# A change to a kernel

A Trainium2 kernel in raw Bass. Each change is traced through the code before it is run; then its result is given, and at the end why.

## The inputs

The reference program's inputs, by name, type and shape:

~~~text
L0_attn_x: float32 [4, 1024, 512]
L0_attn_qkv_w: float32 [1536, 512]
L0_attn_qkv_norm_w: float32 [512]
L0_attn_proj_w: float32 [512, 512]
L0_attn_proj_norm_w: float32 [512]
L0_attn_norm_w: float32 [512]
L0_attn_s: float32 [16]
L0_ffn_w_gate: float32 [2048, 512]
L0_ffn_w_up: float32 [2048, 512]
L0_ffn_w_down: float32 [512, 2048]
~~~

## The kernel

This version passes the check below. Parts that the changes do not touch are left out, as marked.

~~~python
import numpy as np
import concourse.bass as bass
from concourse import mybir
F32, F16, U32, I32 = mybir.dt.float32, mybir.dt.float16, mybir.dt.uint32, mybir.dt.int32
ALU = mybir.AluOpType
ACT = mybir.ActivationFunctionType
AX = mybir.AxisListType
P = 128
D = 512
KT = D // P
HEADS, HD = 16, 32
HPG = P // HD
GROUPS = HEADS // HPG
BATCH, SEQ = 4, 1024
TOK = BATCH * SEQ
BLK = 512
TPB = BLK // P
BPB = SEQ // BLK
NBLK = TOK // BLK
HALF = 2 * P
HID = 2048
HT = HID // P
NQ = 4
HPQ = HT // NQ
STEPS = 2 * GROUPS
SMALL = 280
LN_EPS, RMS_EPS, OUT_EPS = 1e-5, float(np.finfo(np.float32).eps), 1e-6
MAGIC = 1.5 * 2.0 ** 23
LEAST = 1e-12
X_SCALE = 2.0 ** 10
H_SCALE = 2.0 ** 9
QKV_SCALE = 2.0 ** -4
SCORE_SCALE = 2.0 ** -20
QL_SCALE = 2.0 ** -24
OUT_UNIT = 2.0 ** 32
class Count:
    def __init__(self, nc, name, per, before=0):
        self.sem, self.per, self.before = nc.alloc_semaphore(name), per, before
    def at(self, blk, k):
        if isinstance(blk, int):
            return self.before + self.per * blk + k
        return blk * self.per + (self.before + k)
def attention(fill, inner, head):
    f = lambda n: [x for x in (next(fill, None) for _ in range(n)) if x]
    seq = [("Q", 0), ("K", 0), ("V", 0), ("V", 1)] + f(head)
    for s in range(STEPS):
        after, last = s == GROUPS, s + 1 == STEPS
        a, b, c, d, n = inner(s)
        seq += [("SC", s, 0)] + f(a) + [("KT", s)] + [("NR", 0)] * after + [("ST", 0)] * last + f(b)
        seq += [("KV", s), ("O", s, 0)] + [("XN", 0)] * last + [("SC", s, 1)]
        if not last:
            seq += [("Q", s + 1), ("K", s + 1)]
        seq += [("ZT", 0)] * after + f(c) + [("PJ", 0), ("ZT", 1)] * after + f(d) + [("O", s, 1)]
        seq += [("PJ", 1)] * after
        if s + 1 == GROUPS:
            seq += [("V", 2), ("NA", 0), ("V", 3), ("NA", 1)]
        seq += f(n)
    seq += [("TX", 0), ("TX", 1), ("NA", 2), *f(1), ("NA", 3), *f(1), ("NR", 1), ("TH", 0), ("TH", 1), *f(1),
            ("ZT", 2), ("ST", 1), *f(1), ("PJ", 2), ("ZT", 3), ("XN", 1), *f(1), ("TX", 2), ("TX", 3), ("PJ", 3), *f(1),
            ("TH", 2), ("TH", 3)]
    return seq + list(fill)
DVE_KINDS = ("Q", "K", "V", "KT", "KV", "SC", "O", "ZT", "PJ", "D", "TX", "TH", "NA", "NR", "ST", "XN", "U", "WA", "WT", "RD",
             "HX", "FT", "QN", "SS", "SO", "HD", "WN")
def halves_late(seq):
    out, kept = [], []
    def needs(it, low):
        if it[0] == "U" or low[0] == "SL" and it[0] == "SC" or low == ("SL", *it[1:]):
            return True
        return low[0] == "UL" and it[0] == "D" and low[1] < HPQ * (it[1] + 1)
    for it in seq:
        for low in [x for x in kept if needs(it, x)]:
            out.append(low)
            kept.remove(low)
        out.append(it)
        if it[0] in DVE_KINDS and it[0] + str(it[-1]) != "O0":
            out, kept = out + kept, []
        kept += {"U": [("UL", it[1])], "SC": [("SL", *it[1:])]}.get(it[0], [])
    return out + kept
TILES = [[(kind, h) for h in range(HPQ * q, HPQ * (q + 1)) for kind in ("G", "U")] for q in range(NQ)]
DOWN = [[("D", q, c) for c in range(TPB)] for q in range(NQ)]
def mix(q):
    return [x for n in range(TPB) for x in (*TILES[q][2 * n:2 * n + 2], DOWN[q - 1][n])]
def schedule():
    last = STEPS - 1
    return halves_late(attention(iter(TILES[0] + mix(1) + mix(2) + TILES[3] + DOWN[2] + DOWN[3]),
                                 lambda s: (1, 1, 1, 1, int(s < last)), 2))
def first_schedule():
    quarters = lambda kind, n: [(kind, n, i) for i in range(4)]
    hidden = lambda n: [(kind, n, i) for i in range(4) for kind in ("WH", "WC")]
    at = {
        ("G", 0): [("EL", 0), ("S4", 0), *quarters("WA", 0), ("N4", 0), ("SA", 0), ("WT", 0), ("FX", 0), ("FX", 1),
                   *quarters("WA", 1), ("FX", 2), ("FX", 3), ("EM", 0), ("MS", 0), ("WT", 1), *hidden(0), ("WL", 2),
                   *hidden(1), ("WL", 3), ("SA", 1)],
        ("U", 0): [("QN", 0)],
        ("G", 1): [("SA", 2)],
        ("U", 1): [("SA", 3), *quarters("WA", 2), ("SS", 0)],
        ("G", 2): [("WT", 2), ("SO", 0), *quarters("WA", 3)],
        ("U", 2): [*hidden(2), ("RD", 0), ("WL", 4)],
        ("G", 3): [("WT", 3), ("UM", 0), ("RD", 1)],
        ("U", 3): [*hidden(3), ("UM", 1), ("WL", 5), ("RD", 2)],
        ("G", 4): [("HX", 0), ("HX", 1), ("RD", 3)],
        ("U", 4): [("HX", 2), ("HX", 3), *quarters("WA", 4)],
        ("G", 5): [("FT", 0), ("FT", 1), ("SA", 4)],
        ("U", 5): [("FT", 2), ("FT", 3)],
        ("G", 6): [("WT", 4), *hidden(4)[:2], ("SO", 1)],
        ("U", 6): [*hidden(4)[2:4], ("RD", 4), ("HD", 0), ("WN", 0)],
        ("G", 7): [*hidden(4)[4:6], *quarters("WA", 5)],
        ("U", 7): [*hidden(4)[6:], ("WL", 6)],
    }
    rest = ("-", 0)
    later = []
    for n in range(5, len(PIECES)):
        later += [*quarters("WA", n) * (n > 5), rest, rest, ("WT", n), rest, *hidden(n), ("WL", n + 2)]
    later = iter([x for x in later if x[1] < len(PIECES)])
    fill = iter(TILES[0] + TILES[1] + DOWN[0] + TILES[2] + DOWN[1] + TILES[3] + DOWN[2] + DOWN[3])
    seq = [next(fill) for _ in range(16)]
    out = [x for it in seq for x in at.pop(it, []) + [it]]
    for it in attention(fill, lambda s: (0, 1, 1, int(s == STEPS - 1), 1), 0):
        out.append(it)
        for unit in later:
            out.append(unit)
            if unit[0] not in ("WH", "WL"):
                break
    out = halves_late([it for it in out if it != rest])
    assert not at, at
    for q in range(NQ):
        for kind, it in (("gate", ("G", HPQ * q)), ("up", ("U", HPQ * q)), ("down", ("D", q, 0))):
            assert out.index(("WC", PIECES.index((kind, q)), 3)) < out.index(it), (kind, q)
    return out
PIECES = [("gate", 0), ("up", 0), ("gate", 1), ("up", 1), ("down", 0), ("gate", 2), ("up", 2), ("down", 1),
          ("gate", 3), ("up", 3), ("down", 2), ("down", 3)]
SEQUENCE = schedule()
SEQUENCE_0 = first_schedule()
POOL_TERNARY = 2
DVE_PIECES = 2
FIRST_HEADS = 3
FIRST = {"TX": "FX", "TH": "FT"}
N_SHARED = 4
def y_adds(blk):
    return [it for it in (SEQUENCE_0 if isinstance(blk, int) else SEQUENCE) if it[0] in ("D", "PJ")]
def pooled(blk):
    kinds = ("V", "Q", "K", "KT", "KV", "ZT", "PJ", "TX", "TH", "D", "FX", "FT", "WT", "SO")
    return [it for it in (SEQUENCE_0 if isinstance(blk, int) else SEQUENCE) if it[0] in kinds]
assert len(pooled(None)) % N_SHARED == 0
assert pooled(0)[-N_SHARED:] == pooled(None)[-N_SHARED:] and y_adds(0)[-N_SHARED:] == y_adds(None)[-N_SHARED:]
def build(nc, x, qkv_t, proj_t, gate_t, up_t, down_t, qn_w, on_w, pn_w, s_row, s_part, out):
    def sb(name, shape, dt):
        return nc.alloc_sbuf_tensor(name, shape, dt)
    wg = [sb(f"wg_{n}", [P, KT, HID], F16) for n in ("hi", "lo")]
    wu = [sb(f"wu_{n}", [P, KT, HID], F16) for n in ("hi", "lo")]
    wd = [sb(f"wd_{n}", [P, HT, D], F16) for n in ("hi", "lo")]
    wq = sb("wq", [P, KT, 3 * D], F16)
    wp = sb("wp", [P, KT, D], F16)
    stage = sb("stage", [P, 2, 4, 512], F32)
    arena = sb("arena", [P, 8192], F32)
    gated = [[arena[:, 2048 * b + 1024 * n:2048 * b + 1024 * (n + 1)].bitcast(F16)
              .rearrange("p (t n) -> p t n", t=HPQ) for n in range(2)] for b in range(2)]
    y = arena[:, 4096:6144].rearrange("p (c n) -> p c n", c=TPB)
    o = arena[:, 6144:7168].rearrange("p (c n) -> p c n", c=2)
    osq = arena[:, 7168:7680]
    z = [arena[:, 7680 + 256 * n:7936 + 256 * n].bitcast(F16).rearrange("p (k t) -> p k t", k=KT)
         for n in range(2)]
    xt = [sb(f"xt_{n}", [P, KT, BLK], F16) for n in ("hi", "lo")]
    ht = [sb(f"ht_{n}", [P, KT, BLK], F16) for n in ("hi", "lo")]
    xin = sb("xin", [P, 2, D], F32)
    v = [sb(f"v_{n}", [P, 2, D], F16) for n in ("hi", "lo")]
    q_parts = sb("q_parts", [P, 2, HALF], F16)
    k_parts = sb("k_parts", [P, 2, HALF], F16)
    q_stack, k_stack = (sb(n, [3 * HD, HPG, HALF], F16) for n in ("q_stack", "k_stack"))
    ql = sb("ql", [P, 2, HALF], F32)
    kl = sb("kl", [P, HALF], F32)
    kt = [k_parts[:, n, :] for n in range(2)]
    kvm = kl[:, :].rearrange("p (c t) -> p c t", c=2)
    state = sb("state", [P, 2, GROUPS, P], F32)
    state1 = sb("state1", [P, P], F32)
    sm = sb("sm", [P, HPG, P], F32)
    smp = [sb(f"sm_{n}", [P, HPG, P], F16) for n in ("hi", "lo")]
    sg = sb("sg", [P, BLK], F32)
    ramp_diff, ramp, ramp_back = sm[:, 2, :], sm[:, 3, :], sm[:, 0, :]
    first = kl[:, :]
    st6_0 = first[:, 0:24].rearrange("p (c n) -> p c n", c=TPB)
    mv_0 = first[:, 24:32].rearrange("p (c n) -> p c n", c=TPB)
    var_0 = first[:, 32:44].rearrange("p (a c) -> p a c", a=3)
    rs_0 = first[:, 44:52].rearrange("p (a c) -> p a c", a=2)
    mhalf_0 = first[:, 52:60]
    x_late = wd[0][:, 3 * HPQ:4 * HPQ, :].rearrange("p i n -> p (i n)").bitcast(F32).rearrange("p (c n) -> p c n", c=2)
    mask = sb("mask", [P, HEADS, P], F32)
    lam_q = sb("lam_q", [P, GROUPS, P], F32)
    lam_k = sb("lam_k", [P, GROUPS, P], F32)
    diag = sb("diag", [P, P], F32)
    qn_b = sb("qn_b", [P, D], F32)
    on2_b = sb("on2_b", [P, D], F32)
    op_b = sb("op_b", [P, D], F32)
    ident = sb("ident", [P, P], F32)
    small, used = sb("small", [P, SMALL], F32), [0]
    def table(*shape):
        start = used[0]
        used[0] += int(np.prod(shape))
        assert used[0] <= SMALL
        flat = small[:, start:used[0]]
        return flat if len(shape) == 1 else flat.rearrange("p (a b) -> p a b", a=shape[0])
    sr = table(HEADS)
    sp = table(GROUPS)
    head = table(4, HEADS)
    part = table(6, GROUPS)
    pm = table(16)
    pm4 = table(4)
    am = table(16)
    p2 = table(16)
    ip = table(16)
    ws = table(16)
    sgate = table(NQ)
    cu = table(NQ)
    cd = table(NQ)
    keep = table(2, NBLK)
    beta = table(16)
    st6 = table(2, 6)
    idle = table(1)
    mv = table(2, 2)
    var_ab = table(3, 2)
    rs = table(2, 2)
    mhalf = table(4)
    nrm = table(5, 2)
    banks = [nc.alloc_psum_tensor(f"bank{n}", [P, 512], F32) for n in range(8)]
    b_gate, b_up, b_sc, b_o = banks[0], banks[1], banks[2], banks[3]
    shared = banks[4:8]
    def bank_of(it, blk):
        order = pooled(blk)
        key = (FIRST[it[0]], it[1]) if ahead(blk) and it[0] in FIRST else it
        return shared[(order.index(key) - len(order)) % N_SHARED]
    def ahead(blk):
        return isinstance(blk, int) and blk < 0
    C = lambda name, per, before=0: Count(nc, name, per, before)
    pe = {k: C("pe_" + k, n, b) for k, n, b in (
        ("V", 4, 0), ("Q", 8, 0), ("K", 8, 0), ("KT", 8, 0), ("KV", 8, 0), ("SC", 16, 0), ("O", 16, 0),
        ("ZT", 4, 1), ("PJ", 4, 0), ("TX", 4, 4), ("TH", 4, 4), ("G", 16, 0), ("U", 16, 0), ("D", 16, 0))}
    ac = {k: C("act_" + k, n, b) for k, n, b in (
        ("V", 4, 0), ("Q", 8, 0), ("K", 8, 0), ("KT", 8, 0), ("SM", 16, 0), ("SQ", 4, 0), ("Z", 4, 0),
        ("TX", 4, 4), ("TH", 4, 4), ("SILU", 16, 1), ("GH", 16, 0))}
    ve = {k: C("dve_" + k, n, b) for k, n, b in (
        ("V", 4, 0), ("Q", 8, 1), ("K", 8, 1), ("KT", 8, 1), ("KVM", 8, 1), ("S1", 8, 0), ("S2", 8, 0),
        ("SM", 16, 1), ("SL", 16, 0), ("OUT", 8, 1), ("SUM", 4, 1), ("U", 2, 0), ("ZN", 4, 0), ("Z", 4, 1),
        ("Y", 20, 21), ("XN", 4, 4), ("H", 4, 4), ("TX", 4, 4), ("TH", 4, 4), ("VAR", 2, 0),
        ("GT", 16, 1), ("GL", 16, 1), ("CHAIN", 12, 0), ("KEEP", 1, 0), ("QL", 8, 0), ("KL", 8, 0))}
    po = {k: C("pool_" + k, n, b) for k, n, b in (("RS", 2, 0), ("R", 2, 0))}
    ld_x = [C(f"ld_x{n}", 32) for n in range(2)]
    ld_y, st_y = C("ld_y", 16), C("st_y", 64, 16)
    stacked = {k: C("stacked_" + k, 3 * 16 * STEPS) for k in ("Q", "K")}
    def sem(name):
        return nc.alloc_semaphore(name)
    ld_qn, ld_on, ld_first = sem("ld_qn"), sem("ld_on"), [sem(f"ld_first{c}") for c in range(TPB)]
    ld_tab, ld_proj = sem("ld_tab"), sem("ld_proj")
    ld_qkv = [sem(f"ld_qkv{n}") for n in range(KT)]
    ld_piece = [sem(f"ld_piece{n}") for n in range(2)]
    s_ident, s_pool, s_arg, s_exp, s_mask, s_tab = (sem(n) for n in (
        "ident", "pool_chain", "exponents", "exp", "masked", "tables"))
    s_pro, s_sum, s_tern, s_red, s_scale, s_whi, s_ones, s_abs, s_clip = (sem(n) for n in (
        "pro_chain", "beta_sum", "ternary", "piece_max", "piece_scale", "piece_hi",
        "beta_total", "beta_part", "clipped"))
    s_inverse, s_tern_pool, s_total = sem("beta_inverse"), sem("ternary_pool"), sem("beta_read")
    s_spread, s_allmax = sem("piece_max_spread"), sem("piece_max_read")
    s_var0, s_rs0 = sem("first_variance"), sem("first_scale")
    s_wlo = {"dve": sem("piece_lo_dve"), "pool": sem("piece_lo_pool")}
    dram = {"gate": gate_t, "up": up_t, "down": down_t}
    def slot(n):
        return stage[:, n % 2, :, :]
    def piece_parts(n, i):
        kind, q = PIECES[n]
        if kind == "down":
            return [w[:, HPQ * q + i, :] for w in wd]
        h = HPQ * q + i
        return [w[:, :, P * h:P * (h + 1)] for w in (wg if kind == "gate" else wu)]
    def piece_raw(n, i):
        return slot(n)[:, i, :] if PIECES[n][0] == "down" else slot(n)[:, :, P * i:P * (i + 1)]
    def cut(n, quarters=4):
        if n < DVE_PIECES:
            return s_wlo["dve"], 4 * n + quarters
        return s_wlo["pool"], 4 * (n - DVE_PIECES) + quarters
    def raw(c):
        if c < KT:
            w = wd[1 - c // 2][:, :, :].rearrange("p i n -> p (i n)").bitcast(F32)
            return w[:, 3 * D * (c % 2):3 * D * (c % 2 + 1)], wq[:, c, :]
        return arena[:, 6144:8192], wp[:, :, :].rearrange("p k n -> p (k n)")
    def x_tile(blk, c):
        return x_late[:, c % 2, :] if ahead(blk) and c >= 2 else xin[:, c % 2, :]
    def shared_free(it, blk):
        order = pooled(blk)
        key = (FIRST[it[0]], it[1]) if ahead(blk) and it[0] in FIRST else it
        n = order.index(key)
        wrapped = n < N_SHARED
        if wrapped and isinstance(blk, int):
            return None
        other = order[n - N_SHARED]
        kind, k = other[0], other[1] + 1
        if kind == "WT":
            return s_allmax, k
        if kind == "SO":
            return s_total, k
        if kind in ("FX", "FT"):
            cnt = ve["TX" if kind == "FX" else "TH"]
            return cnt.sem, cnt.at(-1, k)
        if kind in ("D", "PJ"):
            cnt, k = ve["Y"], y_adds(blk).index(other) + 1
        else:
            cnt = ve[{"ZT": "Z", "KV": "KVM"}.get(kind, kind)]
        return cnt.sem, cnt.at(blk, k - (cnt.per if wrapped else 0))
    def tensor_item(e, it, blk):
        kind = it[0]
        if kind in ("V", "Q", "K", "KT", "KV", "ZT", "PJ", "TX", "TH", "D"):
            free = shared_free(it, blk)
            if free:
                e.wait_ge(*free)
            bank = bank_of(it, blk)
        def products(dst, lhs, rhs, start=True, stop=True):
            for n, (a, b) in enumerate(zip(lhs, rhs)):
                last = e.matmul(dst, a, b, start=start and n == 0, stop=stop and n == len(lhs) - 1)
            return last
        if kind == "V":
            c = it[1]
            if c == 0 and isinstance(blk, int):
                e.wait_ge(s_tern, POOL_TERNARY)
                e.wait_ge(s_tern_pool, KT - POOL_TERNARY)
# ... lines 323 to 326 left out
        elif kind in ("Q", "K"):
            s = it[1]
            a, j = divmod(s, GROUPS)
            if (kind, s) == ("Q", 0) and isinstance(blk, int):
                e.wait_ge(s_tern, POOL_TERNARY)
                e.wait_ge(s_tern_pool, KT - POOL_TERNARY)
# ... lines 333 to 363 left out
        elif kind == "O":
# ... lines 365 to 374 left out
            for h in range(HPG):
                f = slice(P * j + HD * h, P * j + HD * (h + 1))
                last = products(b_o[:, P * c + HD * h:P * c + HD * (h + 1)],
                                [smp[0][:, h, :], smp[0][:, h, :], smp[1][:, h, :]],
                                [v[n][:, c, f] for n in (0, 1, 0)], start=False, stop=h == HPG - 1)
# ... lines 380 to 386 left out
        elif kind == "PJ":
            c = it[1]
            if c == 0 and isinstance(blk, int):
                e.wait_ge(s_tern_pool, KT + 1 - POOL_TERNARY)
            e.wait_ge(ve["Z"].sem, ve["Z"].at(blk, c + 1))
# ... lines 392 to 400 left out
        elif kind in ("G", "U"):
            h = it[1]
            if (kind, h) == ("G", 0):
                e.wait_ge(ve["TX"].sem, ve["TX"].at(blk, 0))
            if isinstance(blk, int):
                e.wait_ge(*cut(PIECES.index(("gate" if kind == "G" else "up", h // HPQ)), h % HPQ + 1))
            t = slice(P * h, P * (h + 1))
# ... lines 408 to 411 left out
        elif kind == "D":
            _, q, c = it
            e.wait_ge(ve["GL"].sem, ve["GL"].at(blk, HPQ * (q + 1)))
            if c == 0 and isinstance(blk, int):
                e.wait_ge(*cut(PIECES.index(("down", q))))
            g, t = gated[q % 2], slice(P * c, P * (c + 1))
            products(bank[:, :], [g[n][:, i, t] for i in range(HPQ) for n in (0, 0, 1)],
                     [wd[n][:, HPQ * q + i, :] for i in range(HPQ) for n in (0, 1, 0)]).then_inc(pe["D"].sem, 1)
    def scalar_item(e, it, blk):
# ... lines 421 to 424 left out
        elif kind in ("Q", "K"):
            parts = q_parts if kind == "Q" else k_parts
            e.wait_ge(pe[kind].sem, pe[kind].at(blk, it[1] + 1))
            if it[1] or not isinstance(blk, int):
                e.wait_ge(stacked[kind].sem, stacked[kind].at(blk, 48 * it[1]))
            e.activation(parts[:, 0, :], bank_of(it, blk)[:, 0:HALF], ACT.Copy, scale=QKV_SCALE).then_inc(ac[kind].sem, 1)
# ... lines 431 to 457 left out
            e.wait_ge(pe["G"].sem, pe["G"].at(blk, h + 1))
# ... lines 459 to 466 left out
    def vector_item(e, it, blk):
        kind = it[0]
        def lo(dst, src, scale, hi, ready, k):
            e.wait_ge(ready.sem, ready.at(blk, k))
            if scale == 1.0:
                return e.tensor_tensor(dst, src, hi, ALU.subtract)
            return e.scalar_tensor_tensor(out=dst, in0=src, scalar=scale, in1=hi, op0=ALU.mult, op1=ALU.subtract)
        def link(ins):
            chain[0] += 1
            ins.then_inc(ve["CHAIN"].sem, 1)
            e.wait_ge(ve["CHAIN"].sem, ve["CHAIN"].at(blk, chain[0]))
# ... lines 478 to 524 left out
        elif kind == "O":
# ... lines 526 to 530 left out
            e.wait_ge(pe["ZT"].sem, pe["ZT"].at(blk, 2 * a))
            if s == 0 and isinstance(blk, int):
                e.wait_ge(s_tern_pool, KT + 1 - POOL_TERNARY)
            e.tensor_tensor(o[:, :, P * j:P * (j + 1)].rearrange("p c (h d) -> p c h d", h=HPG),
                            b_o[:, 0:HALF].rearrange("p (c h d) -> p c h d", c=2, h=HPG),
                            head[:, 3, HPG * j:HPG * (j + 1)].unsqueeze(1).unsqueeze(3).to_broadcast([P, 2, HPG, HD]),
                            ALU.mult).then_inc(ve["OUT"].sem, 1)
        elif kind == "NA":
# ... lines 539 to 548 left out
                                   op0=ALU.mult, op1=ALU.add).then_inc(ve["U"].sem, 1)
# ... lines 550 to 604 left out
            e.wait_ge(pe["U"].sem, pe["U"].at(blk, h + 1))
# ... lines 606 to 613 left out
    def pool_item(e, it, blk):
        if it[0] == "ST":
            e.wait_ge(ve["VAR"].sem, ve["VAR"].at(blk, it[1] + 1))
            e.tensor_tensor(rs[:, :, :], var_ab[:, 0:2, :], mhalf[:, :].rearrange("p (a b) -> p a b", a=2), ALU.pow)\
                .then_inc(po["RS"].sem, 1)
        elif it[0] == "NR":
            e.wait_ge(ve["U"].sem, ve["U"].at(blk, it[1] + 1))
            e.tensor_tensor(nrm[:, 4, :], nrm[:, 3, :], mhalf[:, 0:2], ALU.pow).then_inc(po["R"].sem, 1)
    def rows(start, n):
        return slice(start, start + n) if isinstance(start, int) else bass.ds(start, n)
    def stack_item(e, it, blk):
        kind, s = it
        parts, stack, hi_at, lo_at = ((q_parts, q_stack, (0, 2), 1) if kind == "Q" else (k_parts, k_stack, (0, 1), 2))
        e.wait_ge(ac[kind].sem, ac[kind].at(blk, s + 1))
        for g in hi_at:
            e.dma_start(stack[HD * g:HD * (g + 1), :, :], parts[:, 0, :]).then_inc(stacked[kind].sem, 16)
        e.wait_ge(ve[kind + "L"].sem, ve[kind + "L"].at(blk, s + 1))
        e.dma_start(stack[HD * lo_at:HD * (lo_at + 1), :, :], parts[:, 1, :]).then_inc(stacked[kind].sem, 16)
    def load_x(e, blk, row, c):
        if ahead(blk):
            e.dma_start(x_tile(blk, c), x[rows(row + P * c, P), :]).then_inc(ld_first[c], 16)
            return
        e.wait_ge(pe["TH"].sem, pe["TH"].at(blk, c - 1))
        e.dma_start(xin[:, c % 2, :], x[rows(row + P * c, P), :]).then_inc(ld_x[c % 2].sem, 16)
    def blocks(e, body):
        body(0)
        with e.Fori(1, NBLK) as blk:
            body(blk)
    with nc.Block() as block:
        @block.sync
        def _(e):
# ... lines 645 to 647 left out
            def load_piece(n):
                kind, q = PIECES[n]
                if n >= 2:
                    e.wait_ge(*cut(n - 2))
                e.dma_start(slot(n), dram[kind][q, :, :, :]).then_inc(ld_piece[n % 2], 16)
# ... lines 653 to 661 left out
            def body(blk):
                row = (blk + 1) % NBLK * BLK
                adds = y_adds(blk)
                for it in SEQUENCE_0 if isinstance(blk, int) else SEQUENCE:
                    if it == ("V", 0):
                        e.wait_ge(st_y.sem, st_y.at(blk, 0))
# ... lines 668 to 685 left out
        def _(e):
            done = [0]
            def link(ins):
                done[0] += 1
                ins.then_inc(s_pool, 1)
                e.wait_ge(s_pool, done[0])
            e.memset(ident[:, :], 0.0).then_inc(s_ident, 1)
            e.wait_ge(s_ident, 1)
            e.affine_select(out=ident[:, :], in_=ident[:, :], compare_op=ALU.not_equal, fill=1.0, base=0,
                            pattern=[[-1, P]], channel_multiplier=1).then_inc(s_ident, 1)
            e.memset(mhalf[:, :], -0.5)
# ... lines 697 to 709 left out
            def mask_exponent(h):
                return e.tensor_scalar(mask[:, h, :], ramp_diff, head[:, 0, h:h + 1], head[:, 1, h:h + 1],
                                       ALU.mult, ALU.add)
            for h in range(FIRST_HEADS):
                mask_exponent(h)
            def first_item(it):
                kind, n = it[:2]
                if kind == "S4":
# ... lines 718 to 724 left out
                    for m in range(NBLK):
                        bound = 0.0 if m % BPB == 0 else float(np.finfo(np.float32).max)
                        e.memset(keep[:, 0, m:m + 1], -bound)
                        e.memset(keep[:, 1, m:m + 1], bound)
                elif kind == "RD" and n >= POOL_TERNARY:
                    w = raw(n)[0]
                    e.wait_ge(s_inverse, 1 if n < KT else 2)
# ... lines 732 to 734 left out
                elif kind == "MS":
                    e.wait_ge(s_exp, 2)
                    e.affine_select(out=mask[:, :, :], in_=mask[:, :, :], compare_op=ALU.is_ge, fill=0.0, base=0,
                                    pattern=[[0, HEADS], [1, P]], channel_multiplier=-1).then_inc(s_mask, 1)
                    e.tensor_scalar(lam_q[:, :, :], lam_q[:, :, :], QL_SCALE, 1.0, ALU.mult, ALU.mult)
# ... lines 740 to 747 left out
            def body(blk):
                for it in SEQUENCE_0 if isinstance(blk, int) else SEQUENCE:
                    first_item(it)
                    pool_item(e, it, blk)
            blocks(e, body)
        @block.scalar
        def _(e):
# ... lines 755 to 793 left out
            def body(blk):
                for it in SEQUENCE_0 if isinstance(blk, int) else SEQUENCE:
                    first_item(it)
                    scalar_item(e, it, blk)
            blocks(e, body)
        @block.tensor
        def _(e):
# ... lines 801 to 820 left out
            def body(blk):
                for it in SEQUENCE_0 if isinstance(blk, int) else SEQUENCE:
                    if it[0] in ("FX", "FT", "WT", "SO"):
                        first_item(it)
                    else:
                        tensor_item(e, it, blk)
            blocks(e, body)
        @block.vector
        def _(e):
            done = [0]
            def link(ins):
                done[0] += 1
                ins.then_inc(s_pro, 1)
                e.wait_ge(s_pro, done[0])
# ... lines 835 to 837 left out
            e.tensor_copy(diag[:, :].rearrange("p (h d) -> p h d", h=HPG),
                          pm4[:, :].unsqueeze(2).to_broadcast([P, HPG, HD]))
            for name in ("Q", "K", "KT", "KVM", "SM", "OUT", "SUM", "Z", "Y", "GT", "GL"):
                e.sem_inc(ve[name].sem, ve[name].before)
            def power(a, b):
                link(e.tensor_scalar(am[:, a:b], am[:, a:b], LEAST, None, ALU.max))
                link(e.tensor_scalar(p2[:, a:b].bitcast(U32), am[:, a:b].bitcast(U32), 0x7F800000, None, ALU.bitwise_and))
                link(e.reciprocal(ip[:, a:b], p2[:, a:b]))
            def first_item(it):
# ... lines 847 to 882 left out
                elif kind == "SO":
# ... lines 884 to 887 left out
                    e.reciprocal(beta[:, 4 + n:5 + n], beta[:, 2 + n:3 + n]).then_inc(s_inverse, 1)
                elif kind == "RD" and n < POOL_TERNARY:
                    w = raw(n)[0]
                    e.wait_ge(s_inverse, 1)
                    link(e.tensor_scalar(w, w, beta[:, 4:5], MAGIC, ALU.mult, ALU.add))
                    e.tensor_scalar(w, w, MAGIC + 1.0, MAGIC - 1.0, ALU.min, ALU.max).then_inc(s_clip, 1)
                elif kind == "HD":
                    link(e.tensor_scalar(beta[:, 6:7], beta[:, 2:3], p2[:, 12:13], 1.0 / H_SCALE, ALU.mult, ALU.mult))
                    link(e.tensor_scalar(beta[:, 7:8], beta[:, 6:7], beta[:, 6:7], OUT_UNIT * HD ** -0.5,
                                         ALU.mult, ALU.mult))
                    e.wait_ge(s_exp, 2)
                    link(e.tensor_scalar(head[:, 3, :], head[:, 2, :], beta[:, 6:7], beta[:, 7:8], ALU.mult, ALU.mult))
                    e.wait_ge(s_tab, 1)
                elif kind == "WN":
                    e.wait_ge(ld_on, 32)
                    link(e.tensor_reduce(am[:, 13:14], op_b[:, :], axis=AX.X, op=ALU.max, apply_absolute_value=True))
# ... lines 904 to 907 left out
                    link(e.tensor_scalar(beta[:, 8:9], beta[:, 3:4], p2[:, 13:14], 1.0 / H_SCALE, ALU.mult, ALU.mult))
                elif kind == "WA":
                    i = it[2]
                    e.wait_ge(ld_piece[n % 2], 16 * (n // 2 + 1))
# ... lines 912 to 938 left out
            def body(blk):
                chain[0] = 0
                if not isinstance(blk, int):
                    e.wait_ge(ve["S2"].sem, ve["S2"].at(blk, 0))
                    e.tensor_scalar(state[:, 0, :, :].rearrange("p j n -> p (j n)"),
# ... lines 944 to 946 left out
                    e.wait_ge(ve["KEEP"].sem, ve["KEEP"].at(blk, 0))
                for it in SEQUENCE_0 if isinstance(blk, int) else SEQUENCE:
                    first_item(it)
                    vector_item(e, it, blk)
                assert chain[0] == ve["CHAIN"].per
            blocks(e, body)
def kernel(L0_attn_x, L0_attn_qkv_w, L0_attn_qkv_norm_w, L0_attn_proj_w, L0_attn_proj_norm_w,
# ... lines 954 to 956 left out
    def a(t):
        return np.asarray(t)
    by_dim = a(L0_attn_qkv_w).reshape(3, GROUPS, HPG, HD, D)
    qkv = np.concatenate([by_dim[:2].transpose(0, 1, 3, 2, 4).reshape(2 * D, D), by_dim[2].reshape(D, D)])
    hidden = lambda w: a(w).T.reshape(KT, P, NQ, HID // NQ).transpose(2, 1, 0, 3)
    arrays = {
        "x": a(L0_attn_x).reshape(TOK, D),
        "qkv_t": qkv.T.reshape(KT, P, 3 * D).transpose(1, 0, 2).reshape(P, KT * 3 * D),
        "proj_t": a(L0_attn_proj_w).T.reshape(KT, P, D).transpose(1, 0, 2).reshape(P, KT * D),
        "gate_t": hidden(L0_ffn_w_gate),
        "up_t": hidden(L0_ffn_w_up),
        "down_t": a(L0_ffn_w_down).T.reshape(NQ, HPQ, P, D).transpose(0, 2, 1, 3),
        "qn_w": a(L0_attn_qkv_norm_w), "on_w": a(L0_attn_norm_w), "pn_w": a(L0_attn_proj_norm_w),
        "s_row": a(L0_attn_s),
        "s_part": np.tile(a(L0_attn_s).reshape(GROUPS, HPG).T, (HD, 1)),
# ... lines 972 to 974 left out
    aps = [nc.dram_tensor(n, t.shape, mybir.dt.from_np(t.dtype), kind="ExternalInput").ap() for n, t in arrays.items()]
    out = nc.dram_tensor("out", (TOK, D), F32, kind="ExternalOutput").ap()
# ... lines 977 to 980 left out
~~~

## The check

Each version is built for the chip and then run in the instruction-level simulator with its race detector on. The run must end, and the outputs must be finite and agree with the reference within bounds. A version can fail by a data race, a semaphore race, a deadlock, NaN or inf, wrong values, a read of memory that it has not written, or a refusal by the build. The simulator fills memory that was never written with NaN and refuses most reads of bytes that still belong to an earlier tile.

## Change 1, to the kernel above

~~~diff
--- before.py
+++ after.py
@@ -103,8 +103,8 @@
         ("G", 5): [("FT", 0), ("FT", 1), ("SA", 4)],
         ("U", 5): [("FT", 2), ("FT", 3)],
         ("G", 6): [("WT", 4), *hidden(4)[:2], ("SO", 1)],
-        ("U", 6): [*hidden(4)[2:4], ("RD", 4), ("HD", 0), ("WN", 0)],
-        ("G", 7): [*hidden(4)[4:6], *quarters("WA", 5)],
+        ("U", 6): [*hidden(4)[2:4], ("RD", 4), ("HD", 0), *quarters("WA", 5)],
+        ("G", 7): [*hidden(4)[4:6], ("WN", 0)],
         ("U", 7): [*hidden(4)[6:], ("WL", 6)],
     }
     rest = ("-", 0)
@@ -113,10 +113,10 @@
         later += [*quarters("WA", n) * (n > 5), rest, rest, ("WT", n), rest, *hidden(n), ("WL", n + 2)]
     later = iter([x for x in later if x[1] < len(PIECES)])
     fill = iter(TILES[0] + TILES[1] + DOWN[0] + TILES[2] + DOWN[1] + TILES[3] + DOWN[2] + DOWN[3])
-    seq = [next(fill) for _ in range(16)]
+    seq = [next(fill) for _ in range(14)]
     out = [x for it in seq for x in at.pop(it, []) + [it]]
-    for it in attention(fill, lambda s: (0, 1, 1, int(s == STEPS - 1), 1), 0):
-        out.append(it)
+    for it in attention(fill, lambda s: (0, 1, 1, int(s == STEPS - 1), 1), 2):
+        out += at.pop(it, []) + [it]
         for unit in later:
             out.append(unit)
             if unit[0] not in ("WH", "WL"):
~~~

### Trace

1. The diff, in order.
   - `at[("U", 6)]` loses `("WN", 0)` and gains `quarters("WA", 5)`; `at[("G", 7)]` takes the reverse. These touch `am`, `beta`, stage slot 1 and `ld_piece[1]`.
   - `seq` takes 14 fill items instead of 16.
   - `attention(..., 2)` emits two fill items after `("V", 1)`.
   - `out += at.pop(it, []) + [it]` places the `at` units inside the attention loop. This touches the first-block order of `WH`, `WC`, `WL` and `WT`, and the semaphores `s_whi`, `s_wlo["pool"]` and `ld_piece`.

2. Which items move? `fill` starts G0, U0, ..., G7, U7. Fourteen items end at U6. `attention` begins Q0, K0, V0, V1, then `f(2)` gives G7, U7, then SC. Both remaining `at` keys are popped there, so `assert not at` holds.

3. Where do the `later` units fall? For n=5, `quarters("WA", 5) * (n > 5)` is empty, so `later` starts rest, rest, WT5, rest, WH5.0, WC5.0, WH5.1, WC5.1. One unit follows each item, and `WH` or `WL` does not break the loop. So Q0 gets rest, K0 rest, V0 WT5, V1 rest, G7 gets WH5.0 and WC5.0, and U7 gets WH5.1 and WC5.1.

4. Full order around G7, with the `at` units ahead of each item: ..., V1, WH4.2, WC4.2, WN0, G7, WH5.0, WC5.0, WH4.3, WC4.3, WL6, U7, WH5.1, WC5.1, SC. Here `hidden(4)[4:6]` is quarter 2 and `hidden(4)[6:]` is quarter 3. In the old order all of piece 4 and WL6 came before Q0. Now one quarter of piece 5 precedes the last quarter of piece 4. `halves_late` moves only `UL` and `SL`, so it does not undo this.

5. Do the asserts in `first_schedule` refuse it? They compare only the `WC` quarter 3 index with G, U or D. WC4.3 is still ahead of `("D", 0, 0)`, and the pieces for q=0 and q=1 gate and up are done early. The `pooled` tail and the count of pooled items do not change: WT5 still lies between V0 and V1. The build survives these.

6. Is WA5 early enough and loaded? WL5 stands at U3, ahead of U6, and the printed wait is `16 * (n // 2 + 1)` = 48 on `ld_piece[1]`. WA5 precedes WT5, as needed. WN0 moves later on the vector queue; its remaining lines are left out, but it still precedes every PJ.

7. What does the count on `s_wlo["pool"]` mean now? `cut(n)` returns `4 * (n - DVE_PIECES) + quarters`, so `cut(4)` is 4*2+4 = 12. Increments 1 to 4 belong to piece 2, 5 to 8 to piece 3, and 9, 10, 11 to WC4.0, WC4.1, WC4.2. The `WC` body is left out, but these constants mean one increment per quarter. The twelfth was WC4.3. It is now WC5.0, and WC4.3 is the thirteenth.

8. Who waits on 12? `load_piece(6)` runs `e.wait_ge(*cut(n - 2))`, hence 12, then `e.dma_start(slot(n), ...)`, where slot 6%2 = 0. Piece 4 is also in slot 0, and quarter 3 is `slot(n)[:, 3, :]` because its kind is "down". After WC5.0 the sync engine may start the load while WC4.3 has still to read that row. The printed wait no longer covers that reader; engines run in parallel, and the Trainium skill's architecture page says they synchronise only through semaphores. Sync reaching WL6 late in its own list does not order it behind the pool engine.

9. Does the swapped order block first? WC5.0 would want the high-part count 21 if `s_whi` follows the same numbering. WH5.0 makes it 20 and WH4.3, next on the scalar queue, makes it 21. Nothing printed makes WH4.3 depend on WC5.0, so the pool engine proceeds. That also puts WH4.3's read of slot 0 ahead of the load, and leaves WC4.3 alone exposed. The lines of `WH` and `WC` are not shown.

10. A second reader of the count: `("D", 0, 0)` waits for the same 12, which no longer covers `wd` lo row 3. It comes much later, so this is the weaker fault.

11. Weighing: no build refusal and no cycle follows from the printed lines. The first fault is the load of piece 6 into slot 0 unordered with WC4.3's read of piece 4. It exists whatever the timing, so a race detector should report it before values are compared. The forecast is a data race on `stage`.

Verdict before the run: it fails with a data race (chance of passing: 5 in 100).

### Result

The version failed with a data race.

~~~text
RaceCondition: Single-core race (core 0)
WRITE(stage) without proper synchronization with prior op READ(stage) which is Pool instruction #79, but this WRITE is only synchronized with Pool instructions through #78. The current op is SDMA packets on HWDGE queue of SP (qSPDynamicHW) engines 0,1,2,3,4,5,6,7,8,9,10,11,12,13,14,15 (#27 on engine 0).
Prior Instruction I-492 :  PL TensorTensor wait:S[piece_hi]>=20 out=[dt.float16@wd_lo_set+1536:[[8192, 128], [1, 512]]] in=[dt.float32@stage_set+1536:[[4096, 128], [1, 512]], dt.float16@wd_hi_set+1536:[[8192, 128], [1, 512]]] op=AluOpType.subtract  update:S[piece_lo_pool]++1
Current Instruction I-92 :  SP DMACopy wait:S[piece_lo_pool]>=12 out=[dt.float32@stage_set:[[4096, 128], [1, 2048]]] in=[dt.float32@up_t_set+524288:[[2048, 128], [1, 2048]]] queue=qSPDynamicHW mode=Copy oob_is_err=True cce_op=AluOpType.bypass single_packet=False ant_dge_precooked=True  update:S[ld_piece0]+=16
~~~

## Trying a fix

Steps 7 and 8 found this. The WRITE is `load_piece(6)` on SP, waiting for `piece_lo_pool` >= 12; the unordered READ is WC4.3, Pool #79, at `stage` offset 1536. Increment 12 is WC5.0, Pool #78. A repair must keep all four quarters of piece 4 ahead of G7.

~~~diff
--- before.py
+++ after.py
@@ -105,6 +105,6 @@
         ("G", 6): [("WT", 4), *hidden(4)[:2], ("SO", 1)],
         ("U", 6): [*hidden(4)[2:4], ("RD", 4), ("HD", 0), *quarters("WA", 5)],
-        ("G", 7): [*hidden(4)[4:6], ("WN", 0)],
-        ("U", 7): [*hidden(4)[6:], ("WL", 6)],
+        ("G", 7): [*hidden(4)[4:], ("WN", 0)],
+        ("U", 7): [("WL", 6)],
     }
     rest = ("-", 0)
~~~

WC4.3 now precedes WC5.0, so it gives increment 12 again, and both `load_piece(6)` and `("D", 0, 0)` wait for what they need. `WH` follows the same order, and `WL6` still precedes `WL7`. G7 and U7 stay inside attention, and WA5 and WN0 keep their new places. The remaining risk is a left-out line that depends on WN0 or WT5 coming at its old place; it looks small. Chance of passing: 88 in 100.

The patched version passed the check.

The patched version passed, and it was not run on a chip. The run confirms that moving WH4.3 and WC4.3 ahead of G7 cures the race; it adds no wait. It gives up only their place just ahead of U7. "all four quarters of piece 4 ahead of G7" asks too much: WH4.3 ahead of WH5.0 and WC4.3 ahead of WC5.0 is enough. Both are needed, since WC4.3 waits for `piece_hi` >= 20 and WH4.3 gives increment 20 only if it comes ahead of WH5.0; the bodies of `WH` and `WC` are left out. The asserts in `first_schedule` still do not compare pieces, and could.

## Why change 1 failed

The rule, from the code and the message: a counting wait covers only the increments issued up to that number. Before the change all 16 first items and their `at` units preceded the `later` units, so piece 4 was complete first. A chip could be harmed, though this was not run: the Trainium skill says engines run in parallel and synchronise only through semaphores, so the DMA may replace data Pool still reads.

The trace in hindsight. The forecast was right. Steps 7 and 8 decided it; the message confirms the 12, the slot, row 3 and one increment per quarter.

Step 10 is false in "It comes much later": `("D", 0, 0)` is the `f(b)` item of step 0, with SC and KT as the only attention items between U7 and it.

Steps 7 and 9 rested on the left-out `WC` and `WH` bodies. The `wait:S[piece_hi]>=20` on I-492 supports step 9's numbering, since 21 for WC5.0 follows it; that wait itself is not printed.

Step 10's second fault, D reading `wd` lo row 3 under a count of 12, is not in the patched version, where 12 is WC4.3.

To carry over. When a reordering interleaves work units that share one counting semaphore, recount which unit delivers each awaited number, and check that every wait still covers the reads it must protect before a buffer is reused and the writes whose data it awaits.
